# Filler matmuls that keep the TensorEngine busy across waits: the start of the first attention's exponent scores, and the preamble and early steps of the second attention

A Trainium2 kernel in raw Bass, reviewed for correctness before it was run.

## The reference

~~~python
import numpy as np
import jax
import jax.numpy as jnp
def _softmax(x, axis=-1):
    return jax.nn.softmax(x, axis=axis)
def _gelu(x):
    return jax.nn.gelu(x, approximate=True)
def _silu(x):
    return jax.nn.silu(x)
def _sigmoid(x):
    return jax.nn.sigmoid(x)
def _layernorm(x, axis=-1, eps=1e-05):
    m = jnp.mean(x, axis=axis, keepdims=True)
    v = jnp.var(x, axis=axis, keepdims=True)
    return (x - m) / jnp.sqrt(v + eps)
def _scatter_add(tgt, idx, src, axis=0):
    return tgt.at[idx].add(src)
def _segment_sum(src, seg, n):
    return jax.ops.segment_sum(src, seg, n)
kernel_name = 'mk_seq_postln_d2_jaxref_r8_3081af'
def setup_inputs(seed: int=0):
    np.random.seed(seed)
    _w = jnp.asarray
    def _L0_attn_setup():
        import jax, jax.numpy as jnp
        import numpy as np
        EMBED_DIM = 128
        NUM_HEADS = 16
        HEAD_DIM = EMBED_DIM // NUM_HEADS
        BATCH = 2
        SEQ = 256
        NEG_INF = float('-inf')
        key = jax.random.key(seed)
        k1, k2, k3, k4, k5 = jax.random.split(key, 5)
        return {'query': jax.random.normal(k1, (BATCH, SEQ, EMBED_DIM), dtype=jnp.float32), 'key': jax.random.normal(k2, (BATCH, SEQ, EMBED_DIM), dtype=jnp.float32), 'value': jax.random.normal(k3, (BATCH, SEQ, EMBED_DIM), dtype=jnp.float32), 'in_proj_weight': jax.random.normal(k4, (3 * EMBED_DIM, EMBED_DIM), dtype=jnp.float32) * (1.0 / np.sqrt(EMBED_DIM)), 'out_proj_weight': jax.random.normal(k5, (EMBED_DIM, EMBED_DIM), dtype=jnp.float32) * (1.0 / np.sqrt(EMBED_DIM))}
    _L0_attn_in = _L0_attn_setup()
    def _L0_ffn_setup():
        import jax, jax.numpy as jnp
        import numpy as np
        B, T, D, E = (4, 128, 128, 8)
        HD = 4 * D
        key = jax.random.key(seed)
        k1, k2, k3, k4 = jax.random.split(key, 4)
        std = 0.5 * D ** (-0.5)
        bound = 3.0 ** 0.5 * std
        x = jax.random.normal(k1, (B, T, D), dtype=jnp.float32)
        router_w = jax.random.normal(k2, (E, D), dtype=jnp.float32) * 0.02
        expert_fc = jax.random.uniform(k3, (E, D, HD), dtype=jnp.float32, minval=-bound, maxval=bound)
        expert_proj = jax.random.normal(k4, (E, D, HD), dtype=jnp.float32) * 0.02
        return {'x': x, 'router_w': router_w, 'expert_fc': expert_fc, 'expert_proj': expert_proj}
    _L0_ffn_in = _L0_ffn_setup()
    def _L1_attn_setup():
        import jax, jax.numpy as jnp
        import numpy as np
        WINDOW_SIZE = [4, 16, 64, 32]
        B, L, H = (8, 256, 128)
        D1 = 32
        key = jax.random.key(seed)
        ks = jax.random.split(key, 8)
        s = 0.02
        return {'query': jax.random.normal(ks[0], (B, L, H), jnp.float32), 'key_in': jax.random.normal(ks[1], (B, L, H), jnp.float32), 'value': jax.random.normal(ks[2], (B, L, H), jnp.float32), 'qkv_w': jax.random.normal(ks[3], (3 * H, H), jnp.float32) * s, 'qkv_b': jnp.zeros((3 * H,), jnp.float32), 'off_w': jax.random.normal(ks[4], (D1, H), jnp.float32) * s, 'lin2_w': jax.random.normal(ks[5], (1, D1), jnp.float32) * s, 'lin2_b': jnp.zeros((1,), jnp.float32)}
    _L1_attn_in = _L1_attn_setup()
    def _L1_ffn_setup():
        import jax, jax.numpy as jnp
        import numpy as np
        B, S, D = (4, 512, 128)
        DD = 4 * D
        N_EXPERTS = 8
        CAPACITY = 1.0
        LN_EPS = 1e-05
        key = jax.random.key(seed)
        ks = jax.random.split(key, 8)
        s1 = 1.0 / np.sqrt(D)
        s2 = 1.0 / np.sqrt(DD)
        return {'x': jax.random.normal(ks[0], (B, S, D), jnp.float32), 'gate_w': jax.random.normal(ks[1], (N_EXPERTS, D), jnp.float32) * 0.02, 'ln_w': jnp.ones((D,), jnp.float32), 'ln_b': jnp.zeros((D,), jnp.float32), 'fc1s': jax.random.normal(ks[2], (N_EXPERTS, DD, D), jnp.float32) * s1, 'b1s': jax.random.normal(ks[3], (N_EXPERTS, DD), jnp.float32) * s1, 'fc2s': jax.random.normal(ks[4], (N_EXPERTS, D, DD), jnp.float32) * s2, 'b2s': jax.random.normal(ks[5], (N_EXPERTS, D), jnp.float32) * s2}
    _L1_ffn_in = _L1_ffn_setup()
    _d = {'L0_attn_query': _L0_attn_in['query'], 'L0_attn_key': _L0_attn_in['key'], 'L0_attn_value': _L0_attn_in['value'], 'L0_attn_in_proj_weight': _L0_attn_in['in_proj_weight'], 'L0_attn_out_proj_weight': _L0_attn_in['out_proj_weight'], 'L0_ffn_router_w': _L0_ffn_in['router_w'], 'L0_ffn_expert_fc': _L0_ffn_in['expert_fc'], 'L0_ffn_expert_proj': _L0_ffn_in['expert_proj'], 'L1_attn_key_in': _L1_attn_in['key_in'], 'L1_attn_value': _L1_attn_in['value'], 'L1_attn_qkv_w': _L1_attn_in['qkv_w'], 'L1_attn_qkv_b': _L1_attn_in['qkv_b'], 'L1_attn_off_w': _L1_attn_in['off_w'], 'L1_attn_lin2_w': _L1_attn_in['lin2_w'], 'L1_attn_lin2_b': _L1_attn_in['lin2_b'], 'L1_ffn_gate_w': _L1_ffn_in['gate_w'], 'L1_ffn_ln_w': _L1_ffn_in['ln_w'], 'L1_ffn_ln_b': _L1_ffn_in['ln_b'], 'L1_ffn_fc1s': _L1_ffn_in['fc1s'], 'L1_ffn_b1s': _L1_ffn_in['b1s'], 'L1_ffn_fc2s': _L1_ffn_in['fc2s'], 'L1_ffn_b2s': _L1_ffn_in['b2s']}
    _x0 = _d['L0_attn_query']
    _d['L0_attn_query'] = jax.random.normal(jax.random.fold_in(jax.random.key(seed), 1), (16, 256, 128), dtype=_x0.dtype)
    del _x0
    return _d
def reference(L0_attn_query, L0_attn_key, L0_attn_value, L0_attn_in_proj_weight, L0_attn_out_proj_weight, L0_ffn_router_w, L0_ffn_expert_fc, L0_ffn_expert_proj, L1_attn_key_in, L1_attn_value, L1_attn_qkv_w, L1_attn_qkv_b, L1_attn_off_w, L1_attn_lin2_w, L1_attn_lin2_b, L1_ffn_gate_w, L1_ffn_ln_w, L1_ffn_ln_b, L1_ffn_fc1s, L1_ffn_b1s, L1_ffn_fc2s, L1_ffn_b2s):
    def _L0_attn_ref(query, key, value, in_proj_weight, out_proj_weight):
        import jax, jax.numpy as jnp
        import numpy as np
        EMBED_DIM = 128
        NUM_HEADS = 16
        HEAD_DIM = EMBED_DIM // NUM_HEADS
        BATCH = 2
        SEQ = 256
        NEG_INF = float('-inf')
        B, T, E = query.shape
        H, D = (NUM_HEADS, HEAD_DIM)
        projected = jnp.einsum('bte,fe->btf', query, in_proj_weight)
        packed = projected.reshape(B, T, 3, H, D).transpose(0, 3, 2, 1, 4)
        q, k, v = (packed[:, :, 0], packed[:, :, 1], packed[:, :, 2])
        q = q / jnp.sqrt(jnp.asarray(D, dtype=q.dtype))
        attention = jnp.einsum('bhtd,bhkd->bhtk', q, k)
        qpos = jnp.arange(T)[:, None]
        kpos = jnp.arange(T)[None, :]
        mask = jnp.where(qpos - kpos >= 0, 0.0, NEG_INF).astype(attention.dtype)
        attention = attention + mask[None, None]
        activation = jax.nn.softmax(attention, axis=-1)
        x = jnp.einsum('bhtk,bhkd->bhtd', activation, v)
        x = x.transpose(0, 2, 1, 3).reshape(B, T, E)
        out = jnp.einsum('bte,fe->btf', x, out_proj_weight)
        return out
    def _L0_ffn_ref(x, router_w, expert_fc, expert_proj):
        import jax, jax.numpy as jnp
        import numpy as np
        B, T, D, E = (4, 128, 128, 8)
        HD = 4 * D
        logits = jnp.einsum('btd,ed->bte', x, router_w)
        probs = jax.nn.softmax(logits, axis=-1)
        expert_ids = jnp.argmax(probs, axis=-1)
        mask = jax.nn.one_hot(expert_ids, E, dtype=x.dtype)
        h = jnp.einsum('btd,edh->ebth', x, expert_fc)
        h = jnp.square(jax.nn.relu(h))
        out_e = jnp.einsum('ebth,edh->ebtd', h, expert_proj)
        output = jnp.einsum('ebtd,bte->btd', out_e, mask)
        return output
    def _L1_attn_ref(query, key_in, value, qkv_w, qkv_b, off_w, lin2_w, lin2_b):
        import jax, jax.numpy as jnp
        import numpy as np
        WINDOW_SIZE = [4, 16, 64, 32]
        B, L, H = (8, 256, 128)
        D1 = 32
        Bq, Lq, Hq = query.shape
        G = len(WINDOW_SIZE)
        d = Hq // G
        qkv = (query @ qkv_w.T + qkv_b).reshape(Bq, Lq, 3, Hq).transpose(2, 0, 1, 3)
        idx = jnp.arange(Lq)
        absdiff = jnp.abs(idx[:, None] - idx[None, :]).astype(jnp.float32)
        win_mask = jnp.where(idx[None, :] < idx[:, None], 1e+18, absdiff)
        dx_base = jax.nn.sigmoid(jax.nn.relu(query) @ off_w.T @ lin2_w.T + lin2_b) * Lq
        scale = 1.0 / np.sqrt(Lq)
        outs = []
        for i, ws in enumerate(WINDOW_SIZE):
            q = qkv[0, :, :, i * d:(i + 1) * d]
            k = qkv[1, :, :, i * d:(i + 1) * d]
            v = qkv[2, :, :, i * d:(i + 1) * d]
            dx = dx_base + ws
            scores = jnp.einsum('bld,bmd->blm', q, k) * scale
            scores = jnp.where(win_mask[None, :, :] > dx, -1e+18, scores) + scores
            attn = jax.nn.softmax(scores, axis=-1)
            outs.append(jnp.einsum('blm,bmd->bld', attn, v))
        return jnp.concatenate(outs, axis=-1)
    def _L1_ffn_ref(x, gate_w, ln_w, ln_b, fc1s, b1s, fc2s, b2s):
        import jax, jax.numpy as jnp
        import numpy as np
        B, S, D = (4, 512, 128)
        DD = 4 * D
        N_EXPERTS = 8
        CAPACITY = 1.0
        LN_EPS = 1e-05
        og_shape = x.shape
        d = og_shape[-1]
        xf = x.reshape(-1, d)
        bs = xf.shape[0]
        n = gate_w.shape[0]
        k = int(bs * CAPACITY) // n
        scores = jax.nn.softmax(xf @ gate_w.T, axis=-1)
        vals, idx = jax.lax.top_k(scores.T, k)
        kept_w = vals.T
        kept_idx = idx.T
        flat_idx = kept_idx.reshape(-1)
        y = xf[flat_idx].reshape(k, n, d)
        mu = y.mean(-1, keepdims=True)
        var = ((y - mu) ** 2).mean(-1, keepdims=True)
        y = (y - mu) * jax.lax.rsqrt(var + LN_EPS) * ln_w + ln_b
        h = jnp.einsum('knd,nfd->knf', y, fc1s) + b1s
        h = jax.nn.gelu(h, approximate=True)
        out = jnp.einsum('knf,ndf->knd', h, fc2s) + b2s
        out = out * kept_w[..., None]
        xf = xf.at[flat_idx].add(out.reshape(k * n, d))
        return xf.reshape(og_shape)
    x = L0_attn_query
    x = _layernorm(x + _L0_attn_ref(x, L0_attn_key, L0_attn_value, L0_attn_in_proj_weight, L0_attn_out_proj_weight), axis=-1)
    x = _layernorm(x + _L0_ffn_ref(x, L0_ffn_router_w, L0_ffn_expert_fc, L0_ffn_expert_proj), axis=-1)
    x = _layernorm(x + _L1_attn_ref(x, L1_attn_key_in, L1_attn_value, L1_attn_qkv_w, L1_attn_qkv_b, L1_attn_off_w, L1_attn_lin2_w, L1_attn_lin2_b), axis=-1)
    x = _layernorm(x + _L1_ffn_ref(x, L1_ffn_gate_w, L1_ffn_ln_w, L1_ffn_ln_b, L1_ffn_fc1s, L1_ffn_b1s, L1_ffn_fc2s, L1_ffn_b2s), axis=-1)
    return x
_drawn_inputs = setup_inputs
def setup_inputs(seed=0):
    import zlib
    import numpy as np
    out = dict(_drawn_inputs(seed))
    spreads = {'L1_attn_qkv_b': (0.0, 0.1), 'L1_ffn_ln_w': (1.0, 0.6), 'L1_ffn_ln_b': (0.0, 0.8)}
    factors = {'L1_attn_off_w': 50.976, 'L1_attn_lin2_w': 47.483, 'L1_ffn_b1s': 8.0, 'L1_ffn_b2s': 8.0}
    for name, (base, spread) in spreads.items():
        noise = np.random.default_rng([zlib.crc32(name.encode()), seed]).standard_normal(out[name].shape)
        drawn = base * np.exp(spread * noise) if base else spread * noise
        out[name] = jnp.asarray(drawn.astype(out[name].dtype))
    for name, factor in factors.items():
        out[name] = (out[name] * factor).astype(out[name].dtype)
    return out
~~~

## The kernel before

This version passed the check below.

Parts that the change does not touch are left out, as marked.

~~~python
import concourse.bass as bass
from concourse import mybir
from collections import namedtuple
from contextlib import ExitStack
f32 = mybir.dt.float32
bf16 = mybir.dt.bfloat16
f16 = mybir.dt.float16
i32 = mybir.dt.int32
ALU = mybir.AluOpType
ACT = mybir.ActivationFunctionType
AX = mybir.AxisListType
D = 128
T = 256
NTOK = 4096
NB = NTOK // T
NT = NTOK // 128
H0 = 16
DH0 = D // H0
BIG = 1e30
MINUS_ONE_TWICE = -1.0058441162109375
EPS = 1e-5
class Seq:
# ... lines 23 to 42 left out
NS = NTOK // 128 + E8 - 1
def hold(A, eng):
    eng.sem_inc(A["held"], 1)
NT_EARLY = 2 * (NTOK // T - 2)
def rank_tokens(nc, pe, ps, ones, below, hot, hot_sb, done):
    mm = nc.tensor.matmul
    for t in range(NT):
# ... lines 50 to 54 left out
        src = hot[:, t, :].unsqueeze(1).broadcast_to([128, n, E8])
        mm(ps[:, t + 1:NT + 1, :], ones[:], src, start=(t == 0), stop=True, skip_group_check=True)
    mm(ps[:, 0:NT, :], below[:], hot[:], start=False, stop=True, skip_group_check=True).then_inc(done, 1)
def attention0(nc, A, x, xT_in, x1d, qkd, wqkvT, woT, wo_cols, routerT, logits, slot, tile_expert, source, preload, NB=NB):
    ctx = ExitStack()
    with ctx:
        def sb(name, shape, dt=f32):
            return ctx.enter_context(nc.sbuf_tensor("a0_" + name, shape, dt))
        def sem(name):
            A["a0_sems"].append(ctx.enter_context(nc.semaphore("a0_" + name)))
            return A["a0_sems"][-1]
        ident, identb = A["ident"], A["identb"]
        HP = H0 // 2
        NQ = 5
# ... lines 69 to 79 left out
        va = [sb(f"va{q}", [128, 2 * HP, 64]) for q in range(3)]
        stack = [sb(f"stack{q}", [128, 2, HP, T], bf16) for q in range(NQ)]
        qs, ks = [s[:, 0] for s in stack], [s[:, 1] for s in stack]
        mx = [sb(f"mx{p}", [128, 2, 51]) for p in range(2)]
        mhi = [sb(f"mhi{p}", [2 * HP, 2, 128], bf16) for p in range(2)]
# ... lines 85 to 94 left out
        psR = ctx.enter_context(nc.psum_tensor("a0_psR", [128, 6, 512], f32))
        psO = ctx.enter_context(nc.psum_tensor("a0_psO", [128, 512], f32))
        psM = ctx.enter_context(nc.psum_tensor("a0_psM", [128, 512], f32))
        CHUNKS = ((0, 1), (1, 5), (5, 8), (8, 12), (12, NB))
# ... lines 99 to 103 left out
        hml_out = [sem(f"hml_out{p}") for p in range(2)]
        stack_in = [sem(f"stack_in{q}") for q in range(NQ)]
        rows_in = [sem(f"rows_in{q}") for q in range(NQ)]
        x1_out = [sem(f"x1_out{p}") for p in range(2)]
        (qk_ps, qk_high, qk_rest, qk_mid, qk_low, v_ps, v_sb, a_ps, a_max, m_sb, mT_ps, mhi_sb, mlo_sb, s_ps, probs, masked,
         pv_done, o_sb, otr_ps, rc_sb, on_sb, onT_ps, onT_sb, y_ps, y_sb, st_sb, mv_sb, ve_sb, rs_sb, nr_sb, x1_sb, lg_sb,
         pre_ps, pre_sb) = (sem(n) for n in (
             "qk_ps qk_high qk_rest qk_mid qk_low v_ps v_sb a_ps a_max m_sb mT_ps mhi_sb mlo_sb s_ps probs masked "
             "pv_done o_sb otr_ps rc_sb on_sb onT_ps onT_sb y_ps y_sb st_sb mv_sb ve_sb rs_sb nr_sb x1_sb lg_sb "
             "pre_ps pre_sb").split())
# ... lines 114 to 126 left out
        numbered = sb("numbered", [128, NS, NT], f16)
        rank = psR[:, 0, 0:(NT + 1) * E8].rearrange("p (t e) -> p t e", e=E8)
        iotas, step, hot_sb, ranked, inner_sb, listed = (
            sem(n) for n in ("iotas", "step", "hot_sb", "ranked", "inner_sb", "listed"))
        block = ctx.enter_context(nc.Block())
        def batch(b):
            return b if 0 <= b < NB else None
        def stages(i):
            return [batch(i + ahead) for ahead in (4, 1, 0, -1, -2)]
        def project_slot(i):
            return 6 if i == -1 else 0
        def max_unit(i, s):
            b = batch(i + 1 if s < 3 else i + 2)
            return None if b is None else (b, s + 5 if s < 3 else s - 3)
        STEPS = range(-4, NB + 2)
        taken = []
        for i in STEPS:
            for s in range(HP):
                if max_unit(i, s):
                    taken.append((a_max, max_unit(i, s)))
                if batch(i) is not None:
                    taken.append((probs, (i, s)))
        place = {(sem_.num, unit): n for n, (sem_, unit) in enumerate(taken)}
        def banks(reader, unit):
            return 2 * (place[reader.num, unit] % 3)
        def wait_banks_free(pe, reader, unit):
# ... lines 153 to 156 left out
        PLANES = ((0, 3), (1, 4), (2, 5), (0, 4), (1, 5), (0, 5))
        def load_stacks(eng, b, slots):
            planes = qkd[b % 2].rearrange("c r f t -> (c r) f t").rearrange("k (g h) t -> g k (h t)", h=HP)
            for n in slots:
                qp, kp = PLANES[n]
                eng.dma_start(stack[b % NQ][n:128:8].rearrange("g c h t -> g c (h t)"), planes[:, qp:kp + 1:kp - qp, :]
                              ).then_inc(stack_in[b % NQ], 16)
        def load_row(eng, b, part, a, x):
            r = 64 * x + 62 + a
            eng.dma_start(qs[b % NQ][r:r + 1], part[b % 2][:, x, :]).then_inc(rows_in[b % NQ], 16)
        @block.sync
        def _(sp):
# ... lines 169 to 176 left out
            for i in STEPS:
                P, V, B, F, G = stages(i)
                if P is not None:
                    if P >= 2:
                        sp.wait_ge(stack_in[(P - 2) % NQ], 16 * 6 * ((P - 2) // NQ + 1))
                    sp.wait_ge(qk_high, P + 1)
                    sp.wait_ge(qk_low, P + 1)
# ... lines 184 to 202 left out
                if P is not None:
                    sp.wait_ge(hml_out[P % 2], 16 * (P // 2 + 1))
                    if P >= NQ:
                        sp.wait_ge(s_ps, HP * (P - NQ + 1))
                    else:
                        sp.wait_ge(ks_set, 1)
                        sp.wait_ge(qs_set, 1)
                    load_stacks(sp, P, range(6) if P >= 1 else range(0, 6, 2))
            for p in range(2):
                sp.wait_ge(x1_out[p], 16 * (NB // 2))
        @block.gpsimd
        def _(pool):
            g = nc.gpsimd
            for m in (ident, identb):
                g.memset(m[:], 0.0)
            g.memset(maskA[:], 0.0)
# ... lines 219 to 222 left out
            g.affine_select(out=maskA[:], in_=maskA[:], pattern=[[0, 2], [-1, 128]], compare_op=ALU.is_ge,
                            fill=-BIG, base=0, channel_multiplier=1)
            g.affine_select(out=ident[:], in_=ident[:], pattern=[[-1, 128]], compare_op=ALU.not_equal, fill=1.0,
                            base=0, channel_multiplier=1).then_inc(consts, 1)
            for q in range(NQ):
                ins = g.memset(ks[q][:].rearrange("p u t -> p (u t)").bitcast(f32), MINUS_ONE_TWICE)
            ins.then_inc(ks_set, 1)
            def causal(b, u):
                pool.wait_ge(probs, HP * b + u + 1)
                diagonal = pr[u][:].rearrange("p x (k e) q -> p (x k) e q", e=2)[:, :, 0, :]
                g.affine_select(out=diagonal, in_=diagonal, pattern=[[0, 4], [1, 128]], compare_op=ALU.is_ge,
                                fill=0.0, base=0, channel_multiplier=-1).then_inc(masked, 1)
            for i in STEPS:
                P, V, B, F, G = stages(i)
# ... lines 237 to 263 left out
                if i == -2:
# ... lines 265 to 267 left out
                    g.memset(A["zero"][:], 0.0)
                    g.memset(A["ones"][:], 1.0)
                    g.memset(A["onesb"][:], 1.0).then_inc(A["consts"], 1)
                    pool.wait_ge(A["consts"], 1)
                if i == -2:
                    for out, pattern, base_ in ((eid, [[0, NT], [1, E8]], -E8), (tid, [[1, NS], [0, E8]], 0),
                                                (which, [[1, NS], [0, NT]], 0), (lane, [[1, 128], [0, NT]], 0)):
                        g.iota(out[:], pattern=pattern, base=base_, channel_multiplier=0, allow_small_or_imprecise_dtypes=True)
                    g.iota(number[:], pattern=[[128, NT]], base=-NTOK // 2, channel_multiplier=1,
                           allow_small_or_imprecise_dtypes=True).then_inc(iotas, 1)
        @block.tensor
        def _(pe):
            mm = nc.tensor.matmul
            pe.wait_ge(wq_scaled, 1)
            def half(x, n):
                return slice(64 * x, 64 * x + n)
            def router_weights():
                pe.wait_ge(centred, 1)
                pe.wait_ge(r_in, 48)
                mm(psO[:, 0:8], centre[:], wr[:], start=True, stop=True).then_inc(pre_ps, 1)
                pe.wait_ge(pre_sb, 1)
                mm(psO[:, 8:16], wc[:], wrc[:], start=True, stop=True).then_inc(pre_ps, 1)
            def max_mask(b, u):
                if u == 0:
                    pe.wait_ge(consts, 1)
                    pe.wait_ge(stack_in[b % NQ], 16 * 6 * (b // NQ + 1))
                wait_banks_free(pe, a_max, (b, u))
                r = banks(a_max, (b, u))
                for x in range(2):
                    mm(psR[:, r + x, 128:384], identb[:], maskA[:], start=True, stop=True)
            def max_scores(b, u):
                r, q, k = banks(a_max, (b, u)), qs[b % NQ], ks[b % NQ]
                for x in range(2):
                    mm(psR[:, r + x, T:384], q[half(x, 62), u, 0:128], k[half(x, 62), u, 0:128], start=False, stop=True,
                       skip_group_check=True, tile_position=(64 * x, 0))
                for x in range(2):
                    last = mm(psR[:, r + x, 0:T], q[half(x, 62), u, 128:T], k[half(x, 62), u, :], start=False, stop=True,
                              skip_group_check=True, tile_position=(64 * x, 0))
                last.then_inc(a_ps, 1)
            def exp_scores(b, u):
                if u == 0:
                    pe.wait_ge(rows_in[b % NQ], 64 * (b // NQ + 1))
                wait_banks_free(pe, probs, (b, u))
                r, q, k = banks(probs, (b, u)), qs[b % NQ], ks[b % NQ]
                for x in range(2):
                    mm(psR[:, r + x, 0:T], k[half(x, 64), u, 0:128], q[half(x, 64), u, :], start=True, stop=True,
                       tile_position=(64 * x, 0))
                for x in range(2):
                    last = mm(psR[:, r + x, T:384], k[half(x, 64), u, 128:T], q[half(x, 64), u, 128:T], start=True, stop=True,
                              tile_position=(64 * x, 0))
                last.then_inc(s_ps, 1)
            def weigh_values(b, g, x):
                for c in range(4):
                    u = 4 * g + c
                    mm(psO[32 * c:32 * c + 32, 0:T], va[b % 3][:, u, 16 * x:16 * x + 32],
                       pr[u][:, x, 0:2, :].rearrange("p k q -> p (k q)"), start=(x == 0), stop=True,
                       skip_group_check=True, tile_position=(0, 32 * c))
                for c in range(4):
                    u = 4 * g + c
                    last = mm(psO[32 * c:32 * c + 32, 128:T], va[b % 3][:, HP + u, 16 * x:16 * x + 32], pr[u][:, x, 2, :],
                              start=False, stop=True, skip_group_check=True, tile_position=(0, 32 * c))
                if x == 1:
                    last.then_inc(pv_done, 1)
            def tr(out, in_):
                return nc.tensor.transpose(out, in_, ident[:])
            def o_transpose(b, g):
                pe.wait_ge(o_sb, 2 * b + g + 1)
                for t in range(2):
                    last = tr(psO[:, 128 * t:128 * t + 128], oT[:, 128 * t:128 * t + 128])
                last.then_inc(otr_ps, 1)
            def out_project(b, t):
                tokens = slice(128 * t, 128 * t + 128)
                o = psM[:, 256 * t:256 * t + D + 8]
                mm(o[:, D:D + 8], xT[:, T * b + 128 * t:T * b + 128 * t + 128], wrc[:], start=True, stop=True)
                return mm(o, onT[:, tokens], won[:], start=False, stop=True, skip_group_check=True)
            for i in STEPS:
                P, V, B, F, G = stages(i)
                for s in range(HP):
                    m = max_unit(i, s)
                    if m:
# ... lines 348 to 375 left out
                    if s == 3 and V is not None:
                        if P is not None:
                            pe.wait_ge(qk_rest, P + 1 if project_slot(i) == 0 else P)
                        else:
                            pe.wait_ge(y_sb, G + 1)
                            pe.wait_ge(lg_sb, G + 1)
# ... lines 382 to 421 left out
            def stream(n):
                for _ in range(n):
                    mm(psR[:, 5, 0:128], ident[:], A["ones"][:], start=True, stop=True)
            rank_tokens(nc, pe, rank, A["onesb"], A["below"], hot, hot_sb, ranked)
            stream(12)
# ... lines 427 to 433 left out
        def _(act):
# ... lines 435 to 447 left out
            for i in STEPS:
                P, V, B, F, G = stages(i)
                for s in range(HP):
# ... lines 451 to 462 left out
                    if s == 4 and V is not None:
                        act.wait_ge(v_ps, V + 1)
                        if V >= 3:
                            act.wait_ge(pv_done, 2 * (V - 3) + 2)
                        else:
                            act.wait_ge(va_set, 2)
                        a.copy(va[V % 3][:].rearrange("p n (x r) -> p n x r", x=2)[:, :, :, 0:DH0].rearrange("p n x r -> p x n r"),
                               psM[:, 0:T].rearrange("p (x n d) -> p x n d", x=2, d=DH0)).then_inc(v_sb, 1)
                    if s == 5 and V is not None:
                        act.wait_ge(mT_ps, V + 1)
                        if V >= 2:
                            act.wait_ge(rows_in[(V - 2) % NQ], 64 * ((V - 2) // NQ + 1))
                        a.copy(mhi[V % 2][:].rearrange("r x q -> r (x q)"), psM[0:2 * HP, 0:T]).then_inc(mhi_sb, 1)
                        if V == 0:
# ... lines 477 to 489 left out
                    if B is not None:
                        act.wait_ge(s_ps, HP * B + s + 1)
                        if B >= 1:
                            act.wait_ge(pv_done, 2 * (B - 1) + s // 4 + 1)
                        r = banks(probs, (B, s))
                        a.activation(pr[s][:, :, 0:3, :].rearrange("p x k q -> p x (k q)"), psR[:, r:r + 2, 0:384], ACT.Exp
                                     ).then_inc(probs, 1)
                    if s == 5 and G is not None:
                        act.wait_ge(nr_sb, G + 1)
# ... lines 499 to 507 left out
        def _(dve):
# ... lines 509 to 560 left out
            for i in STEPS:
                P, V, B, F, G = stages(i)
                if i == -4:
                    for q in range(NQ):
                        ins = v.memset(qs[q][:].rearrange("p u t -> p (u t)").bitcast(f32), 0.0)
                    ins.then_inc(qs_set, 1)
                    dve.wait_ge(consts, 1)
                    v.tensor_scalar(centre[:], ident[:], 1.0 / D, None, ALU.subtract).then_inc(centred, 1)
                for s in range(HP):
                    if s == 0 and G is not None:
# ... lines 571 to 588 left out
                    if s == 5 and V is not None:
                        dve.wait_ge(mhi_sb, V + 1)
                        if V >= 2:
                            dve.wait_ge(rows_in[(V - 2) % NQ], 64 * ((V - 2) // NQ + 1))
                        v.tensor_tensor(mlo[V % 2][:].rearrange("r x q -> r (x q)"), psM[0:2 * HP, 0:T],
                                        mhi[V % 2][:].rearrange("r x q -> r (x q)"), ALU.subtract).then_inc(mlo_sb, 1)
# ... lines 595 to 597 left out
                    if m:
                        b, u = m
                        r = banks(a_max, m)
                        dve.wait_ge(a_ps, HP * b + u + 1)
                        if u == 0 and b >= 2:
                            dve.wait_ge(mT_ps, b - 1)
                        v.tensor_reduce(mx[b % 2][:, :, 2 * u:2 * u + 35:17], psR[:, r:r + 2, 0:384].rearrange("p x (k c) -> p x k c", c=128),
                                        AX.X, ALU.max).then_inc(a_max, 1)
            full = [128, NT, E8]
# ... lines 607 to 614 left out
            dve.wait_ge(A["consts"], 1)
            link(v.tensor_tensor_scan(ends[:], A["ones"][:, 0:E8], tiles[:], 0.0, ALU.mult, ALU.add))
            link(v.tensor_tensor(base[:, 0, :], ends[:], tiles[:], ALU.subtract))
            link(v.scalar_tensor_tensor(token_place[:], base[:].broadcast_to(full), 128.0, rank[:, 0:NT, :], ALU.mult, ALU.add))
# ... lines 619 to 638 left out
BITS, WAYS = 30, 3
ROUNDS = BITS // 2
SEG = 128 // E8
NM, NN, HALFTOK = 16, 32, NTOK // 2
CHUNK = 8
class ChoiceConstants:
    PARTS = 10
# ... lines 646 to 705 left out
def experts0(nc, A, x1d, ys, fc, pj, tile_expert, source, early, attend):
    ctx = ExitStack()
    with ctx:
        def sb(name, shape, dt=f32):
            return ctx.enter_context(nc.sbuf_tensor("e0_" + name, shape, dt))
        def sem(name):
            return ctx.enter_context(nc.semaphore("e0_" + name))
# ... lines 713 to 717 left out
        yt = [sb(f"yt{q}", [128, D]) for q in range(4)]
        psX, psH, psY = ([A["banks"][:, 2 * n + p] for p in range(2)] for n in range(3))
        ROUNDS = (NS + 3) // 4
        TAIL = NS - 4 * (ROUNDS - 1)
        x_in = [sem(f"x_in{q}") for q in range(4)]
        y_out = [sem(f"y_out{q}") for q in range(4)]
        xT_ps, xT_sb, w1_sb, h_ps, relu_sb, h_sb, y_ps, y_sb = (
            sem(n) for n in ("xT_ps", "xT_sb", "w1_sb", "h_ps", "relu_sb", "h_sb", "y_ps", "y_sb"))
        att = attend(ctx, y_out, [ROUNDS if q < TAIL else ROUNDS - 1 for q in range(4)], y_sb)
        block = ctx.enter_context(nc.Block())
        @block.sync
# ... lines 729 to 753 left out
        def _(pe):
            mm = nc.tensor.matmul
            def transpose(s):
                pe.wait_ge(x_in[s.q], 16 * (s.four + 1))
                if later(s):
                    pe.wait_ge(xT_sb, s.n - 1)
                nc.tensor.transpose(psX[s.p][:, 0:128], xt[s.q][:], A["ident"][:]).then_inc(xT_ps, 1)
            def up(s):
                pe.wait_ge(xT_sb, s.n + 1)
# ... lines 763 to 863 left out
WINDOWS = [4, 16, 64, 32]
FAR = 1e9
W1 = T + 128
def attention1(nc, A, x1d, ys, slot, wqkvT, qkvb_col, qkvb_row, off, lin2T, lin2b, gateT, x3d, acc, logits,
               choice, choose,
               ctx, y_out, y_out_times, y_sb, NB=NB):
    def sb(name, shape, dt=f32):
        return ctx.enter_context(nc.sbuf_tensor("a1_" + name, shape, dt))
    def sem(name):
        return ctx.enter_context(nc.semaphore("a1_" + name))
    ident = A["ident"]
    DG = D + E8
    wqk = sb("wqk", [D, 2 * D])
    wvg = sb("wvg", [D, DG])
    PH = DH1 + E8
# ... lines 879 to 916 left out
    x3 = [sb(f"x3{p}", [128, 2, D]) for p in range(2)]
    psS = A["banks"][:, 0:H1]
    psO, psM, psP, psZ = (A["banks"][:, H1 + n] for n in range(4))
    ZC = 400
    SUMS = 192
# ... lines 922 to 927 left out
    (z_sb, n_step, var2, r2_step, rstd2, x2_sb, x2b_sb, x2T_ps, r2T_sb, qk_ps, qk_sb, v_ps, v_sb, th_sb, dx_step, mask_sb,
     a_ps, a_max, nm_sb, nmT_ps, nmT_sb, s_ps, probs, pv_done, on_sb, rc_sb, og_sb, gsum_sb, otr_ps, y3_sb, gl_sb, n3_step, var3, r3_step,
     rstd3, lg_step, lg_sb, x3_sb) = (
        sem(n) for n in "z_sb n_step var2 r2_step rstd2 x2_sb x2b_sb x2T_ps r2T_sb qk_ps qk_sb v_ps v_sb th_sb dx_step mask_sb "
        "a_ps a_max nm_sb nmT_ps nmT_sb s_ps probs pv_done on_sb rc_sb og_sb gsum_sb otr_ps y3_sb gl_sb n3_step var3 r3_step "
        "rstd3 lg_step lg_sb x3_sb".split())
    half = T // 2
    def stages(i):
        return [b if 0 <= b < NB else None for b in (i + 5, i + 4, i + 3, i + 2, i + 2, i + 1, i, i - 1, i - 2)]
    STEPS = range(-5, NB + 2)
    chosen = choose(ctx, lg_sb)
# ... lines 939 to 946 left out
    def sync(sp):
        accv = acc.rearrange("(b t p) d -> b p t d", t=2, p=128)
        x3v = x3d.rearrange("(b t p) d -> b p t d", t=2, p=128)
        for i in STEPS:
            L, N, P, V, K, M, E, F, X = stages(i)
# ... lines 952 to 964 left out
    def gpsimd(pool):
# ... lines 966 to 1000 left out
        for i in STEPS:
            L, N, P, V, K, M, E, F, X = stages(i)
# ... lines 1003 to 1010 left out
                pool.wait_ge(y_in[N % 2], 32 * (N // 2 + 1))
                pool.wait_ge(x2_sb, N - 1)
                g.tensor_tensor(z[N % 2][:], x1t[N % 2][:], yg[N % 2][:], ALU.add).then_inc(z_sb, 1)
            if N is not None and i < 0:
                norm_rows(N)
            if L is not None and L >= 2:
                load(L)
            if P is not None and i >= 0:
                if i == 0:
                    pool.wait_ge(w_in, 16 * 8)
                pool.wait_ge(x2_sb, P + 1)
                if P >= 5:
                    pool.wait_ge(y3_sb, P - 4)
                g.tensor_tensor(x2b[P % 5][:], x2[P % 2][:], vb[:].broadcast_to([128, 2, D]), ALU.add).then_inc(x2b_sb, 1)
            if X is not None:
                if X == 0:
                    pool.wait_ge(pre_sb, 3)
                pool.wait_ge(gl_sb, X + 1)
                g.tensor_tensor(gl[X % 2][:], gl[X % 2][:], vbg[:].broadcast_to([128, 2, E8]), ALU.add).then_inc(lg_step, 1)
                pool.wait_ge(lg_step, X + 1)
                g.tensor_tensor(logits[:, 2 * X:2 * X + 2, :], gl[X % 2][:], roots[:, 2 * X:2 * X + 2, :].broadcast_to([128, 2, E8]), ALU.mult
                                ).then_inc(lg_sb, 1)
            if N is not None and i >= 0:
                norm_rows(N)
            if 0 <= i - 2 < choice.PARTS:
                choice.make(pool, i - 2)
        chosen.gpsimd(pool)
    def tensor(pe):
        mm = nc.tensor.matmul
        def unread(n):
            for _ in range(n):
                mm(psO[:, 0:128], ident[:], A["ones"][:], start=True, stop=True)
        pe.wait_ge(w_in, 16 * 8)
        mm(psZ[:, 0:1], wof[:], wl[:], start=True, stop=True, tile_position=(0, 0)).then_inc(pre_ps, 1)
        pe.wait_ge(consts_dve, 1)
        mm(psZ[:, 8:16], centre[:], wg[:], start=True, stop=True).then_inc(pre_ps, 1)
        pe.wait_ge(pre_sb, 2)
        mm(psZ[:, 16:24], bcol[:, 2:3].broadcast_to([128, 128]), wgc[:], start=True, stop=True).then_inc(pre_ps, 1)
        pe.wait_ge(y_sb, NS)
        unread(36)
        pe.wait_ge(pre_sb, 3)
        def rows(h):
            return slice(32 * h, 32 * h + 32)
        def scores_for_max(b):
            pe.wait_ge(mask_sb, b + 1)
            pe.wait_ge(qk_sb, b + 1)
            q, k = qT[b % 4], kT[b % 4]
            for h in range(H1):
                if h % 2 == 0 and b >= 2:
                    pe.wait_ge(probs, 2 * (b - 2) + h // 2 + 1)
                mm(psS[:, h, 0:W1], far[:], mk[b % 3][:, h, :], start=True, stop=True)
            for h in range(H1):
                mm(psS[:, h, T:W1], q[rows(h), 128:T], k[rows(h), 128:T], start=False, stop=True,
                   skip_group_check=True, tile_position=(32 * h, 0))
            for h in range(H1):
                last = mm(psS[:, h, 0:T], q[rows(h), 0:128], k[rows(h), :], start=False, stop=True,
                          skip_group_check=True, tile_position=(32 * h, 0))
            last.then_inc(a_ps, 1)
        def scores(b):
            q, k, m = qT[b % 4], kT[b % 4], nmT[b % 2]
            for h in range(H1):
                if h % 2 == 0:
                    if b + 1 < NB:
                        pe.wait_ge(a_max, 2 * (b + 1) + h // 2 + 1)
                    else:
                        pe.wait_ge(probs, 2 * (b - 1) + h // 2 + 1)
                for c in range(3):
                    cols = slice(128 * c, 128 * c + 128)
                    mm(psS[:, h, cols], mk[b % 3][:, h, cols], far[:], start=(c == 0), stop=True, skip_group_check=True)
            pe.wait_ge(nmT_sb, b + 1)
            for h in range(H1):
                mm(psS[:, h, 0:T], minus[0][rows(h), :], m[rows(h), :].unsqueeze(1).broadcast_to([32, 2, 128]),
                   start=False, stop=True, skip_group_check=True, tile_position=(32 * h, 0))
            for h in range(H1):
                mm(psS[:, h, T:W1], minus[1][rows(h), :], m[rows(h), :], start=False, stop=True, skip_group_check=True,
                   tile_position=(32 * h, 0))
            for h in range(H1):
                mm(psS[:, h, 0:128], k[rows(h), 0:128], q[rows(h), 0:128], start=False, stop=True,
                   skip_group_check=True, tile_position=(32 * h, 0))
            for h in range(H1):
                last = mm(psS[:, h, 128:W1], k[rows(h), 128:T], q[rows(h), :], start=False, stop=True,
                          skip_group_check=True, tile_position=(32 * h, 0))
            last.then_inc(s_ps, 1)
        def weigh_values(b):
            pe.wait_ge(v_sb, b + 1)
            pe.wait_ge(probs, 2 * b + 2)
            if b >= 1:
                pe.wait_ge(on_sb, b)
            p = pr[b % 2]
            for h in range(H1):
                mm(psO[rows(h), 0:T], va[b % 5][:, 1, rows(h)], p[:, h, 128:W1], start=True, stop=True,
                   tile_position=(0, 32 * h))
            for h in range(H1):
                mm(psO[rows(h), 0:128], va[b % 5][:, 0, rows(h)], p[:, h, 0:128], start=False, stop=True,
                   skip_group_check=True, tile_position=(0, 32 * h))
            for h in range(H1):
                mm(psO[rows(h), T:2 * T], A["ones"][:, 0:32], p[:, h, 128:W1], start=False, stop=True,
                   skip_group_check=True, tile_position=(0, 32 * h))
            for h in range(H1):
                last = mm(psO[rows(h), T:T + 128], A["ones"][:, 0:32], p[:, h, 0:128], start=False, stop=True,
                          skip_group_check=True, tile_position=(0, 32 * h))
            last.then_inc(pv_done, 1)
        for i in STEPS:
            L, N, P, V, K, M, E, F, X = stages(i)
            if M is not None:
                scores_for_max(M)
            if V is not None:
                pe.wait_ge(qk_sb, V + 1)
                for t in range(2):
                    mm(psP[:, DG * t:DG * t + DG], x2T[:, 128 * t:128 * t + 128], wvg[:], start=True, stop=True)
                for t in range(2):
                    last = mm(psP[:, ZC + t:ZC + t + 1], r2T[:, 128 * t:128 * t + 128], weff[:], start=True, stop=True)
                last.then_inc(v_ps, 1)
                if V <= 1:
                    unread(3)
            if F is not None:
                weigh_values(F)
            if P is not None:
                pe.wait_ge(x2_sb, P + 1)
                if P >= 1:
                    pe.wait_ge(th_sb, P)
                for t in range(2):
                    last = nc.tensor.transpose(psP[:, 128 * t:128 * t + 128], x2[P % 2][:, t, :], ident[:])
                last.then_inc(x2T_ps, 1)
                if P <= 2:
                    unread(3)
            if E is not None:
                scores(E)
            if P is not None:
                pe.wait_ge(r2T_sb, P + 1)
                for c in range(2):
                    last = mm(psP[:, T * c:T * c + T], wqk[:, D * c:D * c + D], x2T[:], start=True, stop=True)
                last.then_inc(qk_ps, 1)
                if P == 0:
                    unread(3)
            if F is not None:
                pe.wait_ge(on_sb, F + 1)
                if F >= 1:
                    pe.wait_ge(og_sb, F)
                for t in range(2):
                    mm(psM[:, T * t + SUMS:T * t + SUMS + H1], oT[:, T + 128 * t:T + 128 * t + 128], pick[:], start=True, stop=True)
                for t in range(2):
                    last = mm(psM[:, T * t:T * t + H1 * PH], oT[:, 128 * t:128 * t + 128], idg[:].rearrange("p h c -> p (h c)"),
                              start=True, stop=True)
                last.then_inc(otr_ps, 1)
            if M is not None:
                pe.wait_ge(nm_sb, M + 1)
                if M >= 1:
                    pe.wait_ge(nmT_sb, M)
                nc.tensor.transpose(psZ[:, 0:128], nm[M % 2][:].rearrange("p h s -> p (h s)"), ident[:]).then_inc(nmT_ps, 1)
        chosen.tensor(pe)
    def scalar(act):
# ... lines 1163 to 1176 left out
        for i in STEPS:
            L, N, P, V, K, M, E, F, X = stages(i)
# ... lines 1179 to 1198 left out
            if E is not None:
# ... lines 1200 to 1202 left out
                for j in range(2):
                    a.activation(pr[E % 2][:, 2 * j:2 * j + 2, :], psS[:, 2 * j:2 * j + 2, 0:W1], ACT.Exp).then_inc(probs, 1)
            if X is not None:
                act.wait_ge(rstd3, X + 1)
# ... lines 1207 to 1233 left out
    def vector(dve):
        v = nc.vector
        v.tensor_scalar(centre[:], ident[:], 1.0 / D, None, ALU.subtract)
        v.tensor_scalar(far[:], ident[:], -BIG, None, ALU.mult)
        v.memset(idg[:], 0.0).then_inc(idg_zero, 1)
        v.tensor_copy(pick[:], ident[:, 0:128:32])
        dve.wait_ge(idg_zero, 1)
        v.tensor_copy(idg[:, :, 0:DH1], ident[:].rearrange("p (h c) -> p h c", h=H1))
        v.tensor_reduce(lead[0][:], ident[:, 0:128:32], AX.X, ALU.add)
        v.tensor_reduce(lead[1][:], ident[:, 2:128:32], AX.X, ALU.add).then_inc(consts_dve, 1)
        dve.wait_ge(consts_dve, 1)
        for t in range(2):
# ... lines 1246 to 1258 left out
        for i in STEPS:
            L, N, P, V, K, M, E, F, X = stages(i)
# ... lines 1261 to 1325 left out
CAP = NTOK // E8
F1 = 4 * D
def choose1(nc, A, logits, scored, ids, w1, w2, fc1T, fc2T, w_in, choice, ctx, scores_sb):
    f16 = mybir.dt.float16
    NC = NT // CHUNK
    def sb(name, shape, dt=f32):
        return ctx.enter_context(nc.sbuf_tensor("c1_" + name, shape, dt))
    def sem(name):
        return ctx.enter_context(nc.semaphore("c1_" + name))
# ... lines 1335 to 1360 left out
    lists = sb("lists", [128, NN, E8], f16)
    psT, psC, psE, psG, psI, psZ = (A["banks"][:, n] for n in range(6))
    (step, p_sb, p_exp, x_sb, t_ps, sc_sb, cand_sb, c_sb, c_ps, kept, thr_sb, row_ps, mask_sb,
     ranked, hotm_sb, weighted_act, weighted_dve, list_ps, list_sb, ids_ps, pb_out, own_sb, var_sb, rows_sb) = (sem(n) for n in
# ... lines 1365 to 1394 left out
    def tensor(pe):
        mm = nc.tensor.matmul
        pe.wait_ge(x_sb, 1)
        for u in range(2):
            last = nc.tensor.transpose(psT[:, 128 * u:128 * u + 128],
                                       byx[:, u].rearrange("p e s -> p (e s)"), A["ident"][:])
        last.then_inc(t_ps, 1)
        pe.wait_ge(choice.made, 1)
# ... lines 1403 to 1423 left out
    def vector(dve):
# ... lines 1425 to 1440 left out
        v.tensor_tensor(notbelow[:], A["below"][:], A["onesb"][:], ALU.subtract)
        v.tensor_reduce(own[:, 0, :], A["ident"][:].rearrange("p (m e) -> p e m", e=E8), AX.X, ALU.add).then_inc(own_sb, 1)
        dve.wait_ge(choice.made, 1)
        v.tensor_copy(cand[:], bits[:, 0, :]).then_inc(cand_sb, 1)
# ... lines 1445 to 1509 left out
def experts1(nc, A, tab, acc, out, ids, w1, w2, w_in, b1c, b2c, lnw, lnb):
    ctx = ExitStack()
    R = D + E8 + 1
    C = CAP // 128
    AHEAD = 3
    RING = AHEAD + 1
    with ctx:
        def sb(name, shape, dt=f32):
            return ctx.enter_context(nc.sbuf_tensor("e1_" + name, shape, dt))
        def sem(name):
            return ctx.enter_context(nc.semaphore("e1_" + name))
        def psum(name):
            return ctx.enter_context(nc.psum_tensor("e1_" + name, [128, 512], f32))
# ... lines 1523 to 1532 left out
        G = 4
        NG = NT // G
# ... lines 1535 to 1653 left out
        def _(pe):
            mm = nc.tensor.matmul
            def transpose_in(e):
# ... lines 1657 to 1659 left out
                for a in range(C):
                    last = nc.tensor.transpose(psX[:, 128 * a:128 * a + 128], yn[e % 2][:, a, :], A["ident"][:])
                last.then_inc(x_ps, 1)
            def up(e):
# ... lines 1664 to 1695 left out
def build(nc, x, xT, qkv0, wo0, wo0c, router, fc, pj, qkv1, b1col, b1row, off, lin2, lin2b, gate, lnw, lnb, fc1, b1s, fc2, b2s, out):
    ctx = ExitStack()
    with ctx:
        def sb(name, shape, dt=f32):
            return ctx.enter_context(nc.sbuf_tensor(name, shape, dt))
        def sem(name):
            return ctx.enter_context(nc.semaphore(name))
        def dram(name, shape, dt=f32):
            return nc.dram_tensor(name, shape, dt).ap()
        A = {"ident": sb("ident", [128, 128]), "identb": sb("identb", [128, 128], bf16),
# ... lines 1706 to 1729 left out
        with nc.psum_tensor("banks", [128, 8, 512], f32) as A["banks"]:
# ... lines 1731 to 1733 left out
def kernel(**inputs):
# ... lines 1735 to 1769 left out
    args = [nc.dram_tensor(n, v.shape, mybir.dt.from_np(v.dtype), kind="ExternalInput").ap() for n, v in arrays.items()]
    out = nc.dram_tensor("out_x", (NTOK, D), f32, kind="ExternalOutput").ap()
# ... lines 1772 to 1775 left out
~~~

## The change

The change fills stretches in which the TensorEngine would wait with matmuls whose results nobody uses, so that its clock stays high when the real work arrives. In the first attention, `exp_scores` takes its PSUM banks before it waits for the max rows, and for the first two batches it runs six filler matmuls into the first of those banks. In the second attention, six fillers go behind the second preamble product, the later run shrinks from 36 to 32, and the third value projection gets eight.

~~~diff
--- before.py
+++ after.py
@@ -304,12 +304,15 @@
                     last = mm(psR[:, r + x, 0:T], q[half(x, 62), u, 128:T], k[half(x, 62), u, :], start=False, stop=True,
                               skip_group_check=True, tile_position=(64 * x, 0))
                 last.then_inc(a_ps, 1)
             def exp_scores(b, u):
+                wait_banks_free(pe, probs, (b, u))
+                r, q, k = banks(probs, (b, u)), qs[b % NQ], ks[b % NQ]
+                if u == 0 and b <= 1:
+                    for _ in range(6):
+                        mm(psR[:, r, 0:128], ident[:], A["ones"][:], start=True, stop=True)
                 if u == 0:
                     pe.wait_ge(rows_in[b % NQ], 64 * (b // NQ + 1))
-                wait_banks_free(pe, probs, (b, u))
-                r, q, k = banks(probs, (b, u)), qs[b % NQ], ks[b % NQ]
                 for x in range(2):
                     mm(psR[:, r + x, 0:T], k[half(x, 64), u, 0:128], q[half(x, 64), u, :], start=True, stop=True,
                        tile_position=(64 * x, 0))
                 for x in range(2):
@@ -1043,12 +1046,13 @@
         pe.wait_ge(w_in, 16 * 8)
         mm(psZ[:, 0:1], wof[:], wl[:], start=True, stop=True, tile_position=(0, 0)).then_inc(pre_ps, 1)
         pe.wait_ge(consts_dve, 1)
         mm(psZ[:, 8:16], centre[:], wg[:], start=True, stop=True).then_inc(pre_ps, 1)
+        unread(6)
         pe.wait_ge(pre_sb, 2)
         mm(psZ[:, 16:24], bcol[:, 2:3].broadcast_to([128, 128]), wgc[:], start=True, stop=True).then_inc(pre_ps, 1)
         pe.wait_ge(y_sb, NS)
-        unread(36)
+        unread(32)
         pe.wait_ge(pre_sb, 3)
         def rows(h):
             return slice(32 * h, 32 * h + 32)
         def scores_for_max(b):
@@ -1120,10 +1124,10 @@
                     mm(psP[:, DG * t:DG * t + DG], x2T[:, 128 * t:128 * t + 128], wvg[:], start=True, stop=True)
                 for t in range(2):
                     last = mm(psP[:, ZC + t:ZC + t + 1], r2T[:, 128 * t:128 * t + 128], weff[:], start=True, stop=True)
                 last.then_inc(v_ps, 1)
-                if V <= 1:
-                    unread(3)
+                if V <= 2:
+                    unread(3 if V <= 1 else 8)
             if F is not None:
                 weigh_values(F)
             if P is not None:
                 pe.wait_ge(x2_sb, P + 1)
~~~

## The check

The check is the build for the chip, then a run in the instruction-level simulator with its race detector on. The run must end, and the outputs must be finite and agree with the reference within bounds. The ways it can end:

A. it passes
B. a data race: two accesses to the same memory (SBUF, PSUM or DRAM) that nothing orders, a PSUM bank conflict among them
C. a semaphore race: a wait that different increments can meet, or an increment or clear that is not ordered with a wait and can change what the wait sees
D. deadlock or hang: instructions wait on each other for ever, whether the build finds the cycle, the simulator stops, or the run times out
E. NaN or inf turns up in an output or on the way
F. wrong values: finite, but they differ from the reference by more than the check allows
G. a read of memory that was never written or still holds another tile's data, or an access out of bounds
H. the build refuses the kernel: no space, an operand or instruction that the hardware rules do not allow, or a check of the builder such as low-precision accumulation
I. the chip stops the program with an error

## The review, before the run

**Reordered waits in `exp_scores`.** Both waits still precede the real matmuls, and neither producer depends on the other wait having passed. For unit (0,0) the bank wait concerns the third unit before it. Those units run max (1,3), (1,4), (1,5), then probs (0,0), so it waits for `a_max` of (1,3). That comes earlier in every engine's program, so no cycle arises.

**Filler output in `psR[:, r, 0:128]`.** It is written after `wait_banks_free`. The real product then overwrites 0:256 and 256:384 with `start=True`. No filler value survives, and no accumulation group is open. Safe.

**Filler operands in `exp_scores`.** `ident` is covered by `pe.wait_ge(consts, 1)` in `max_mask`. `A["ones"]` is different. Pool writes it at its step -2, and the signal is `A["consts"]`. No PE line shown waits for that semaphore.
- The earlier PE reader, `stream(12)`, runs after the whole loop, by which time many Pool results have been consumed.
- The new reader runs at step 0, before any `masked` result can have been used.
- It also runs before `rows_in`, because that wait now follows the fillers.
- `consts` and `ks_set` are raised before Pool's loop. `stack_in` for batches 0 and 1 stems from steps -4 and -3.
- Only a Pool product of step -2 or -1, such as `m_sb` if Pool makes it, could order the memset before this read. That code is not shown.

**`unread(6)` in the second attention's preamble.** `unread` writes `psO[:, 0:128]`. With H1 = 4, `psO` is `A["banks"][:, 4]`. In `experts0` the generator gives `psY` banks 4 and 5, so `psO` is `psY[0]`.
- NS = 32 + 8 - 1 = 39, so the last slot is 38. With alternating buffers, the last expert output lies in bank 4.
- `tensor(pe)` must follow the experts' PE program, since it waits for `y_sb` to reach NS.
- The old order was `pe.wait_ge(y_sb, NS)` and then `unread(36)`, so every expert output had been copied out first. The new six writes come before that wait.
- The preamble products before them only touch `psZ`, bank 7, which the experts do not use.
- The waits ahead of the six are `w_in` and `consts_dve`. `consts_dve` is raised by VectorE. It covers the copy of slot 38 if VectorE makes that copy and its program comes first.
- If ScalarE makes the copy, PE writes the same columns of bank 4 while they are being read, and nothing orders the two. The Trainium skill's PSUM page says such an overlap on one bank and quadrant is not arbitrated: it raises an error, and readers mostly get wrong data.
- Passing `y_sb` into `attention1` for this wait suggests that the other waits did not already give the ordering.

**`unread(8)` at V = 2.** V = i + 2, so this is i = 0, where F = -1 is None. The first `weigh_values` comes at i = 1 and starts each quadrant with `start=True`. `psO` has no reader yet, and `y_sb` has been waited for. Safe.

**Counts.** No filler increments a semaphore. The totals of `pre_ps`, `s_ps` and `v_ps` are unchanged.

**Shapes, space and numerics.** All fillers are [128,128] fp32, the form that `stream` and `unread` already build. They add no allocation and feed no result.

**Least trust.** The `unread(6)` placed above `pe.wait_ge(y_sb, NS)` deserves the least. Next comes the early read of `A["ones"]` without its semaphore. Either one ends as unordered accesses under a race detector, even where the timing happens to work out. Wrong values or a NaN read would be secondary outcomes.

Chances: A 30%, B 60%, C 1%, D 1%, E 1%, F 2%, G 4%, H 0.5%, I 0.5%.

Forecast: B

## The result

The version failed with a data race.

~~~text
RaceCondition: Single-core race (core 0)
READ(ones) without proper synchronization with prior op WRITE(ones) which is Pool instruction #36, but this READ is only synchronized with Pool instructions through #29.
Prior Instruction I-443 :  PL Memset out=[dt.float32@ones_set:[[128, 128], [1, 128]]] mode=Const constant=1065353216 
Current Instruction I-997 :  PE Matmult wait:S[a0_a_max]>=12 out=[dt.float32@a0_psR_set+2048:[[3072, 128], [1, 128]]] in=[dt.float32@ones_set:[[128, 128], [1, 128]], dt.float32@ident_set:[[128, 128], [1, 128]]] start_tensor_calc=True stop_tensor_calc=True tile_size=(128, 128) tile_position=(0, 0) 
~~~

## The repair

A later version passed the same check. Against the failing version:

~~~diff
--- before.py
+++ after.py
@@ -301,18 +301,20 @@
                     mm(psR[:, r + x, T:384], q[half(x, 62), u, 0:128], k[half(x, 62), u, 0:128], start=False, stop=True,
                        skip_group_check=True, tile_position=(64 * x, 0))
                 for x in range(2):
                     last = mm(psR[:, r + x, 0:T], q[half(x, 62), u, 128:T], k[half(x, 62), u, :], start=False, stop=True,
                               skip_group_check=True, tile_position=(64 * x, 0))
                 last.then_inc(a_ps, 1)
             def exp_scores(b, u):
                 wait_banks_free(pe, probs, (b, u))
                 r, q, k = banks(probs, (b, u)), qs[b % NQ], ks[b % NQ]
+                if u == 0 and b == 0:
+                    pe.wait_ge(A["consts"], 1)
                 if u == 0 and b <= 1:
                     for _ in range(6):
                         mm(psR[:, r, 0:128], ident[:], A["ones"][:], start=True, stop=True)
                 if u == 0:
                     pe.wait_ge(rows_in[b % NQ], 64 * (b // NQ + 1))
                 for x in range(2):
                     mm(psR[:, r + x, 0:T], k[half(x, 64), u, 0:128], q[half(x, 64), u, :], start=True, stop=True,
                        tile_position=(64 * x, 0))
                 for x in range(2):
@@ -1034,26 +1036,26 @@
                 g.tensor_tensor(logits[:, 2 * X:2 * X + 2, :], gl[X % 2][:], roots[:, 2 * X:2 * X + 2, :].broadcast_to([128, 2, E8]), ALU.mult
                                 ).then_inc(lg_sb, 1)
             if N is not None and i >= 0:
                 norm_rows(N)
             if 0 <= i - 2 < choice.PARTS:
                 choice.make(pool, i - 2)
         chosen.gpsimd(pool)
     def tensor(pe):
         mm = nc.tensor.matmul
-        def unread(n):
+        def unread(n, ps=psO):
             for _ in range(n):
-                mm(psO[:, 0:128], ident[:], A["ones"][:], start=True, stop=True)
+                mm(ps[:, 0:128], ident[:], A["ones"][:], start=True, stop=True)
         pe.wait_ge(w_in, 16 * 8)
         mm(psZ[:, 0:1], wof[:], wl[:], start=True, stop=True, tile_position=(0, 0)).then_inc(pre_ps, 1)
         pe.wait_ge(consts_dve, 1)
         mm(psZ[:, 8:16], centre[:], wg[:], start=True, stop=True).then_inc(pre_ps, 1)
-        unread(6)
+        unread(6, psP)
         pe.wait_ge(pre_sb, 2)
         mm(psZ[:, 16:24], bcol[:, 2:3].broadcast_to([128, 128]), wgc[:], start=True, stop=True).then_inc(pre_ps, 1)
         pe.wait_ge(y_sb, NS)
         unread(32)
         pe.wait_ge(pre_sb, 3)
         def rows(h):
             return slice(32 * h, 32 * h + 32)
         def scores_for_max(b):
             pe.wait_ge(mask_sb, b + 1)
~~~

## Which parts matter

Each of these was run through the same check:

- only the part of the repair at lines 310 to 310 (from `if u == 0 and b <= 1:`) of the failing version: failed with a data race ("PsumBankConflict: PSUM bank conflict (core 0): Activation READ(banks) and the earlier PE WRITE(banks) both use PSUM bank 4, partitions 0-31, and nothing orders them: the earlier instruction is PE instruction #2498 and engine Activation is only synchronized with PE instructions through #2490. Two engines may not access one 2048-byte PSUM bank within the same 32-partition quadrant at the same time, reads included and whether or not their bytes overlap (here partitions 0-127 on PE and 0-127 on Activation): the bank is one single-ported RAM per partition and")
- only the part of the repair at lines 1043 to 1045 (from `def unread(n):`) of the failing version: failed with a data race, as before
- the repair without its part at lines 310 to 310 (from `if u == 0 and b <= 1:`) of the failing version: failed with a data race, as before
- the repair without its part at lines 1050 to 1050 (from `unread(6)`) of the failing version: failed with a data race ("PsumBankConflict: PSUM bank conflict (core 0): Activation READ(banks) and the earlier PE WRITE(banks) both use PSUM bank 4, partitions 0-31, and nothing orders them: the earlier instruction is PE instruction #2498 and engine Activation is only synchronized with PE instructions through #2490. Two engines may not access one 2048-byte PSUM bank within the same 32-partition quadrant at the same time, reads included and whether or not their bytes overlap (here partitions 0-127 on PE and 0-127 on Activation): the bank is one single-ported RAM per partition and")

## Why

The change carries two independent unordered accesses. The run stopped at the first of them.

**First fault: the read of `A["ones"]` in `exp_scores`.** The fillers `mm(psR[:, r, 0:128], ident[:], A["ones"][:], start=True, stop=True)` read a buffer that Pool fills with `g.memset(A["ones"][:], 1.0)` at its step -2. Completion is announced by `A["consts"]`, on the `onesb` memset that follows. No wait on PE up to this point covers that memset: the message says the read is "only synchronized with Pool instructions through #29", while the write is Pool #36.

The instruction can be located by counting. In `taken`, the entries are the max units of batch 0 (0 to 7), max (1,0) to (1,4) (8 to 12), max (1,5) (13) and then probs (0,0) (14). So `banks` gives 2 * (14 % 3) = 4, which is element offset 4 * 512 = 2048, as in `a0_psR_set+2048`. Three entries back is max (1,3), the twelfth `a_max` increment, which matches `S[a0_a_max]>=12`. The failing matmul is therefore the first filler of unit (0,0), at step i = 0. The bank wait it carries is on VectorE's `a_max`. The checker credits the read, with every wait before it, with Pool only through #29.

**Second fault: `unread(6)` above `pe.wait_ge(y_sb, NS)`.** `unread` wrote `psO`, which is bank H1 = 4 of `A["banks"]`. In `experts0`, `psY` is banks 4 and 5. The six writes came before the wait that covers the copies out of the expert outputs. The run with only the first repair reached this one: "Activation READ(banks) and the earlier PE WRITE(banks) both use PSUM bank 4". The old code placed its `unread(36)` after the wait.

**The repair.**
- `pe.wait_ge(A["consts"], 1)` under `u == 0 and b == 0` removes the first fault. It stands before the first filler, and PE's program order carries it to batch 1. This is a real ordering edge. The repair without it failed with a data race, as before.
- `unread(6, psP)` removes the second fault. `psP` is bank H1 + 2 = 6, outside the experts' banks 0 to 5, so the conflict itself is gone. The repair without this line failed with the bank 4 conflict.
- `def unread(n, ps=psO)` only makes that call possible. Alone it left the failure as it was.

Both cures are needed, since each alone still failed, and together they pass. `unread(32)` still writes `psO`, but after the `y_sb` wait. Together with the eight fillers at V = 2 and the moved bank wait it remains in the passing version, so none of these is at fault.

**Not settled.** The copying lines of the experts' ScalarE program are not printed, so which expert slot the Activation read belongs to is open. Whether putting the first fillers behind the `rows_in` wait would also have ordered them was not run.

## On a chip

The early read of `ones` would do little harm to values: by the code, each filler's output is overwritten by a later `start=True` product before use. The bank 4 write could do real harm: the Trainium skill's PSUM page says overlapping accesses by two engines to one bank and quadrant raise an error and mostly give the reader wrong data, and by the code a filler landing before the copy would replace columns of that bank with ones. Whether the accesses would overlap in time was not measured on a chip.

## The review in hindsight

The forecast B was right, and both accesses that the runs confirmed were named. The deciding step for the reported one was: "No PE line shown waits for that semaphore", followed by the comparison with `stream(12)`, which runs after the whole loop. The count "max (1,3), (1,4), (1,5), then probs (0,0)" also matches the wait value 12 in the message. The finding on `unread(6)`, that `psO` is `psY[0]`, is confirmed by the two runs that cured the first fault and kept the six fillers in `psO`; the reader was Activation, the case the review singled out as dangerous.

The ranking by trust did not match the order of the report. The review gave the least trust to `unread(6)` and put the `A["ones"]` read "Next". The fillers in `exp_scores` belong to the first attention, which feeds the experts and so runs earlier. Of the two unordered accesses, that one was reported first.

## What to carry to other kernels

A filler instruction whose result nobody uses still reads its operands and writes its output bank, so each needs the same ordering as real work. When such an instruction moves earlier, check that a wait on the same engine covers the producer of every operand at the new place, even if a later use of the same buffer was safe. Check also which earlier phase owns the physical PSUM bank under another name, and whether the wait that closed that phase now comes after the write. One reported race does not mean there is only one: here curing the first exposed the second.
